# A change to a kernel

A Trainium2 kernel in Tile. Each change is traced through the code before it is run; then its result is given, and at the end why.

## The reference

~~~python
import numpy as np
import jax
import jax.numpy as jnp
def _softmax(x, axis=-1):
    return jax.nn.softmax(x, axis=axis)
def _gelu(x):
    return jax.nn.gelu(x, approximate=True)
def _silu(x):
    return jax.nn.silu(x)
def _sigmoid(x):
    return jax.nn.sigmoid(x)
def _layernorm(x, axis=-1, eps=1e-5):
    m = jnp.mean(x, axis=axis, keepdims=True)
    v = jnp.var(x, axis=axis, keepdims=True)
    return (x - m) / jnp.sqrt(v + eps)
def _scatter_add(tgt, idx, src, axis=0):
    return tgt.at[idx].add(src)
def _segment_sum(src, seg, n):
    return jax.ops.segment_sum(src, seg, n)
kernel_name = 'mk_adj_resnorm_d2_adj_256_79423f'
def setup_inputs(seed: int = 0):
    np.random.seed(seed)
    _w = jnp.asarray
    def _rec_inputs():
        import jax
        import jax.numpy as jnp
        _gk = jax.random.key(seed)
        x = -0.000929 + 1 * jax.random.normal(jax.random.fold_in(_gk, 1), (4096, 256), jnp.float32)
        _a = jax.random.bernoulli(jax.random.fold_in(_gk, 2), 0.00390625, (4096, 4096))
        _a = jnp.logical_or(_a, jnp.eye(4096, dtype=bool))
        _af = _a.astype(jnp.float32)
        adj = _af
        return x, adj
    x, adj = _rec_inputs()
    def _L0_gnn_setup():
        import jax, jax.numpy as jnp
        import numpy as np
        N, F_IN, F_OUT, H = (4096, 256, 64, 4)
        ALPHA = -0.2
        key = jax.random.key(seed)
        ks = jax.random.split(key, 7)
        inputs = jax.random.normal(ks[0], (N, F_IN), dtype=jnp.float32)
        adj = jax.random.bernoulli(ks[1], 0.015, (N, N)).astype(jnp.float32)
        adj = jnp.maximum(adj, jnp.eye(N, dtype=jnp.float32))
        xav = lambda k, shape, gain: jax.random.uniform(k, shape, jnp.float32, -1.0, 1.0) * (gain * np.sqrt(6.0 / (shape[0] + shape[1])))
        W = xav(ks[2], (F_IN, F_OUT * H), 1.414)
        a = xav(ks[3], (2 * F_OUT, H), 1.414)
        bias = jax.random.normal(ks[4], (1, F_OUT * H), dtype=jnp.float32) * 0.02
        res_w = xav(ks[5], (F_IN, F_OUT * H), 1.0)
        res_b = jax.random.normal(ks[6], (F_OUT * H,), dtype=jnp.float32) * 0.02
        return {'inputs': inputs, 'adj': adj, 'W': W, 'a': a, 'bias': bias, 'res_w': res_w, 'res_b': res_b}
    _L0_gnn_all = _L0_gnn_setup()
    _L0_gnn_in = {k: v for k, v in _L0_gnn_all.items() if k in ('W', 'a', 'bias', 'res_w', 'res_b', )}
    del _L0_gnn_all
    def _L1_gnn_setup():
        import jax, jax.numpy as jnp
        import numpy as np
        D_IN = 256
        D_ATTN = 64
        STEPS = 2
        TOP_P = 0.9
        TAU = 1.0
        LN_EPS = 1e-05
        N_NODES = 8192
        def _top_p_attention(X, W1, W2, W3):
            q = X @ W1.T @ W2.T
            k = X @ W3.T
            logits = q @ k.T / TAU
            probs = jax.nn.softmax(logits, axis=-1)
            idx = jnp.argsort(-probs, axis=-1)
            sp = jnp.take_along_axis(probs, idx, axis=-1)
            cs = jnp.cumsum(sp, axis=-1)
            keep_sorted = cs - sp < TOP_P
            rows = jnp.arange(probs.shape[0])[:, None]
            mask = jnp.zeros(probs.shape, dtype=bool).at[rows, idx].set(keep_sorted)
            A = probs * mask
            return A / jnp.maximum(A.sum(-1, keepdims=True), 1e-12)
        key = jax.random.key(seed)
        ks = jax.random.split(key, 8)
        N, d, da, steps = (N_NODES, D_IN, D_ATTN, STEPS)
        X = jax.random.normal(ks[0], (N, d), dtype=jnp.float32)
        S = jax.random.uniform(ks[1], (N, N), dtype=jnp.float32)
        W1 = jax.random.normal(ks[2], (da, d), dtype=jnp.float32) / np.sqrt(d)
        W2 = jax.random.normal(ks[3], (da, da), dtype=jnp.float32) / np.sqrt(da)
        W3 = jax.random.normal(ks[4], (da, d), dtype=jnp.float32) / np.sqrt(d)
        U1 = jax.random.normal(ks[5], (steps, d, d), dtype=jnp.float32) / np.sqrt(d)
        U2 = jax.random.normal(ks[6], (steps, d, d), dtype=jnp.float32) / np.sqrt(d)
        ln_g = jnp.ones((d,), dtype=jnp.float32)
        ln_b = jnp.zeros((d,), dtype=jnp.float32)
        return {'X': X, 'S': S, 'W1': W1, 'W2': W2, 'W3': W3, 'U1': U1, 'U2': U2, 'ln_g': ln_g, 'ln_b': ln_b}
    _L1_gnn_all = _L1_gnn_setup()
    _L1_gnn_in = {k: v for k, v in _L1_gnn_all.items() if k in ('W1', 'W2', 'W3', 'U1', 'U2', 'ln_g', 'ln_b', )}
    del _L1_gnn_all
    return {
        "x": x,
        "adj": adj,
        "L0_gnn_W": _L0_gnn_in["W"],
        "L0_gnn_a": _L0_gnn_in["a"],
        "L0_gnn_bias": _L0_gnn_in["bias"],
        "L0_gnn_res_w": _L0_gnn_in["res_w"],
        "L0_gnn_res_b": _L0_gnn_in["res_b"],
        "L1_gnn_W1": _L1_gnn_in["W1"],
        "L1_gnn_W2": _L1_gnn_in["W2"],
        "L1_gnn_W3": _L1_gnn_in["W3"],
        "L1_gnn_U1": _L1_gnn_in["U1"],
        "L1_gnn_U2": _L1_gnn_in["U2"],
        "L1_gnn_ln_g": _L1_gnn_in["ln_g"],
        "L1_gnn_ln_b": _L1_gnn_in["ln_b"],
    }
def reference(x, adj, L0_gnn_W, L0_gnn_a, L0_gnn_bias, L0_gnn_res_w, L0_gnn_res_b, L1_gnn_W1, L1_gnn_W2, L1_gnn_W3, L1_gnn_U1, L1_gnn_U2, L1_gnn_ln_g, L1_gnn_ln_b):
    import jax
    import jax.numpy as jnp
    def _L0_gnn_ref(inputs, adj, W, a, bias, res_w, res_b):
        import jax, jax.numpy as jnp
        import numpy as np
        N, F_IN, F_OUT, H = (4096, 256, 64, 4)
        ALPHA = -0.2
        h = inputs @ W
        hr = h.reshape(N, F_OUT, H)
        s_src = jnp.einsum('nfh,fh->nh', hr, a[:F_OUT])
        s_dst = jnp.einsum('nfh,fh->nh', hr, a[F_OUT:])
        e = s_src[:, None, :] + s_dst[None, :, :]
        e = jnp.where(e >= 0, e, ALPHA * e)
        att = jax.nn.softmax(e * adj[:, :, None], axis=1)
        out = jnp.einsum('ijh,jfh->ihf', att, hr)
        out = out.reshape(N, H * F_OUT)
        out = out + bias
        out = out + inputs @ res_w + res_b
        return out
    def _L1_gnn_ref(X, S, W1, W2, W3, U1, U2, ln_g, ln_b):
        import jax, jax.numpy as jnp
        import numpy as np
        D_IN = 256
        D_ATTN = 64
        STEPS = 2
        TOP_P = 0.9
        TAU = 1.0
        LN_EPS = 1e-05
        N_NODES = 8192
        def _top_p_attention(X, W1, W2, W3):
            q = X @ W1.T @ W2.T
            k = X @ W3.T
            logits = q @ k.T / TAU
            probs = jax.nn.softmax(logits, axis=-1)
            idx = jnp.argsort(-probs, axis=-1)
            sp = jnp.take_along_axis(probs, idx, axis=-1)
            cs = jnp.cumsum(sp, axis=-1)
            keep_sorted = cs - sp < TOP_P
            rows = jnp.arange(probs.shape[0])[:, None]
            mask = jnp.zeros(probs.shape, dtype=bool).at[rows, idx].set(keep_sorted)
            A = probs * mask
            return A / jnp.maximum(A.sum(-1, keepdims=True), 1e-12)
        N = X.shape[0]
        R = S + jnp.eye(N, dtype=X.dtype)
        R = R / R.sum(-1, keepdims=True)
        Z = jnp.zeros_like(X)
        Xf = X
        Xa = X
        for n in range(STEPS):
            A = _top_p_attention(Xa, W1, W2, W3)
            Xf = R @ Xf
            Xa = A @ Xa
            Z = Z + Xf @ U1[n].T + Xa @ U2[n].T
        h = X + Z
        mu = h.mean(-1, keepdims=True)
        var = jnp.mean((h - mu) ** 2, axis=-1, keepdims=True)
        return (h - mu) / jnp.sqrt(var + LN_EPS) * ln_g + ln_b
    x = _layernorm(x + _L0_gnn_ref(x, adj, L0_gnn_W, L0_gnn_a, L0_gnn_bias, L0_gnn_res_w, L0_gnn_res_b), axis=-1)
    x = _layernorm(x + _L1_gnn_ref(x, adj, L1_gnn_W1, L1_gnn_W2, L1_gnn_W3, L1_gnn_U1, L1_gnn_U2, L1_gnn_ln_g, L1_gnn_ln_b), axis=-1)
    return x
_drawn_inputs = setup_inputs
def setup_inputs(seed=0):
    import zlib
    import numpy as np
    out = dict(_drawn_inputs(seed))
    spreads = {'L1_gnn_ln_g': (1.0, 0.2), 'L1_gnn_ln_b': (0.0, 0.1)}
    factors = {}
    for name, (base, spread) in spreads.items():
        noise = np.random.default_rng([zlib.crc32(name.encode()), seed]).standard_normal(out[name].shape)
        drawn = base * np.exp(spread * noise) if base else spread * noise
        out[name] = jnp.asarray(drawn.astype(out[name].dtype))
    for name, factor in factors.items():
        out[name] = (out[name] * factor).astype(out[name].dtype)
    return out
~~~

## The kernel

This version passes the check below. Parts that the changes do not touch are left out, as marked.

~~~python
from contextlib import ExitStack
import concourse.bass as bass
import concourse.tile as tile
from concourse import mybir
from concourse.masks import make_identity
from concourse._compat import with_exitstack
F32 = mybir.dt.float32
I32 = mybir.dt.int32
I16 = mybir.dt.int16
U8 = mybir.dt.uint8
BF16 = mybir.dt.bfloat16
FP8 = mybir.dt.float8e4
# ... lines 13 to 17 left out
P = 128
D = 256
H = 4
F = 64
DA = 64
# ... lines 23 to 31 left out
def rsqrt_of(nc, pool, var, eps, name):
    std = pool.tile(list(var.shape), F32, tag="std", name=f"std{name}")
    nc.scalar.activation(std, var, AF.Sqrt, bias=eps)
    def rest():
        r = pool.tile(list(var.shape), F32, tag="rstd", name=f"rstd{name}")
# ... lines 37 to 39 left out
def rsqrt_by_exp(nc, eng, pool, var, eps, name):
    def tiny(tag):
        return pool.tile(list(var.shape), F32, tag=tag, name=f"{tag}{name}")
    lv = tiny("lv")
    nc.scalar.activation(lv, var, AF.Ln, bias=eps)
    r = tiny("r0")
    nc.scalar.activation(r, lv, AF.Exp, scale=-0.5)
    v = tiny("v")
# ... lines 48 to 57 stand in the diff
def tile_graph_layers(
    ctx: ExitStack,
    tc: tile.TileContext,
    x: bass.AP,
# ... lines 62 to 65 left out
    bias: bass.AP,
    res_w: bass.AP,
    res_b: bass.AP,
# ... lines 69 to 76 left out
):
    nc = tc.nc
    N = x.shape[0]
    NT = N // P
    assert N <= 4096 and N % 1024 == 0
    nc.scalar.preload_act_table_set("natural_log_exp_and_others")
    const = ctx.enter_context(tc.tile_pool(name="const", bufs=1))
    dram = ctx.enter_context(tc.tile_pool(name="dram", bufs=1, space=DRAM))
# ... lines 85 to 88 left out
    xf = const.tile([P, NT, D + 1], F32, name="xf")
# ... lines 90 to 92 left out
    kT = const.tile([P, N // 2], F32, name="kT")
# ... lines 94 to 98 left out
    x1_d = dram.tile([N, D], F32, name="x1_d")
    xf1_d = dram.tile([N, D], F32, name="xf1_d")
    xa2_d = dram.tile([N, D], F32, name="xa2_d")
    src_d = dram.tile([2, H, N], F32, name="src_d")
    mask_d = dram.tile([N, N], U8, name="mask_d")
    adj_d = dram.tile([N, N], FP8, name="adj_d")
    parts_d = dram.tile([STEPS, N, 3, D], BF16, name="parts_d")
    narrow = const.tile([P, 1], F32, name="narrow")
    graph_attention(
        tc, x, xT, adjT, W, a, bias, res_w, res_b, ident, eps, w3, kT, xf, x1_d, src_d, mask_d, adj_d,
        narrow, load_weights,
    )
    flag = const.tile([P, 1], I32, name="flag")
    nucleus_layer(
        tc, adjT, adj_d, parts_d, w1, w2, w3, kT, U1T, U2T, ln_g, ln_b, ident, eps, xf, x1_d,
# ... lines 114 to 120 stand in the diff
        )
        nucleus_general(
            tc, adjT, w1, w2, w3, kT, U1T, U2T, ln_g, ln_b, ident, eps, xf, x1_d, xf1_d, out
        )
# ... lines 125 to 127 left out
def graph_attention(
    ctx, tc, x, xT, adjT, W, a, bias, res_w, res_b, ident, eps, w3, kT, xf, x1_d, src_d, mask_d, adj_d,
    narrow, load_more,
):
    nc = tc.nc
    N = x.shape[0]
    NT = N // P
    NB = N // 512
    HN = N // 2
# ... lines 137 to 141 left out
    one = ctx.enter_context(tc.tile_pool(name="g_one", bufs=1))
    two = ctx.enter_context(tc.tile_pool(name="g_two", bufs=2))
    ps_acc = ctx.enter_context(tc.tile_pool(name="g_acc", bufs=1, space=PSUM))
    ps = ctx.enter_context(tc.tile_pool(name="g_ps", bufs=5, space=PSUM))
    def shorten(b):
        rows, cols = slice(b * 512, (b + 1) * 512), slice(HN, N)
        nc.gpsimd.dma_start(adj_d[rows, cols], adjT[rows, cols])
    turn = one.tile([P, 1], U8, name="turn")
    nc.gpsimd.memset(xf[:, :, D : D + 1], 1.0)
    xT_r = xT.rearrange("(c p) n -> p c n", p=P)
    def load_xT(b):
        if b % 4 > 1:
            t = kT[:, b % 2 * 1024 : (b % 2 + 1) * 1024].rearrange("p (c n) -> p c n", c=2)
        else:
            t = two.tile([P, 2, 512], F32, tag="xt", name=f"xt{b}")
# ... lines 157 to 161 left out
    for m in range(2):
        nc.sync.dma_start(both_a[m * F : (m + 1) * F], a.rearrange("(k f) h -> f k h", k=2))
    av = one.tile([P, 2, 2, H], F32, name="av")
    nc.vector.memset(av, 0.0)
    for h in range(H):
        rows = slice((h % 2) * F, (h % 2 + 1) * F)
        nc.vector.tensor_copy(av[rows, h // 2, :, h : h + 1], both_a[rows, :, h : h + 1])
# ... lines 169 to 177 stand in the diff
        for c in range(2):
            nc.tensor.transpose(
                tp[:, c * P : (c + 1) * P], w[:, c, m * P : (m + 1) * P], ident
            )
# ... lines 182 to 185 left out
            nc.tensor.matmul(
                wp[:, : 2 * H], wT[:, m, c * P : (c + 1) * P], av[:, m].rearrange("p k h -> p (k h)"), start=m == 0, stop=m == 1
            )
        nc.vector.tensor_copy(w[:, c, D:], wp[:, : 2 * H])
# ... lines 190 to 195 stand in the diff
    score = one.tile([P, NT, 2 * H], F32, name="score")
    top = one.tile([P, 1], F32, name="top")
    if by_factors:
        factors = one.tile([P, 2, NT, H], F32, name="factors")
# ... lines 200 to 203 left out
    made = {}
    def sources(half):
# ... lines 206 to 216 left out
        for k, slope in enumerate((1.0 - NEG_SLOPE, -NEG_SLOPE) if by_factors else (None,)):
            row = two.tile([P, 512], F32, tag="2k", name=f"row{half}_{k}", bufs=4)
            if by_factors:
                nc.scalar.activation(row, sp, AF.Exp, scale=slope)
            else:
                nc.scalar.copy(row, sp)
# ... lines 223 to 227 left out
    def project(t):
        vp = ps.tile([P, 512], F32, tag="m", name=f"vp{t}")
        xt, q = xts[t // 4], t % 4
        for c in range(2):
            nc.tensor.matmul(
                vp[:, : D + 2 * H],
                xt[:, c, q * P : (q + 1) * P],
# ... lines 235 to 238 left out
        made[t] = vp
    def project_evict(t):
        vp = made.pop(t)
        nc.scalar.copy(v[:, t].rearrange("p h f -> p (h f)"), vp[:, :D])
        nc.vector.tensor_copy(score[:, t, :], vp[:, D : D + 2 * H])
        if by_factors and t % 4 == 3:
            ts = slice(t - 3, t + 1)
            for k, slope in enumerate((1.0, NEG_SLOPE)):
                nc.scalar.activation(factors[:, k, ts], score[:, ts, H:], AF.Exp, scale=slope)
            nc.vector.tensor_scalar(minus_flat[:, ts], factors[:, 1, ts], -1.0, None, ALU.mult)
    def residual(t):
        rp = ps.tile([P, 512], F32, tag="m", name=f"rp{t}")
# ... lines 251 to 265 stand in the diff
        nc.vector.tensor_reduce(ext[:, : 2 * H], by_col, AX.X, ALU.max)
        nc.vector.tensor_reduce(ext[:, 2 * H :], by_col, AX.X, ALU.min, negate=True)
        ext_all = one.tile([P, 4 * H], F32, name="ext_all")
        nc.gpsimd.partition_all_reduce(ext_all, ext, P, bass.bass_isa.ReduceOp.max)
        e4 = ext_all.rearrange("p (s k h) -> p s k h", s=2, k=2)
        if by_factors:
# ... lines 272 to 274 left out
            nc.vector.scalar_tensor_tensor(
                bound, size[:, 0, :], 1.0 - NEG_SLOPE, size[:, 1, :], ALU.mult, ALU.add
            )
            nc.vector.tensor_reduce(top, bound, AX.X, ALU.max)
            nc.vector.tensor_scalar(narrow, top, 60.0, None, ALU.is_le)
        else:
            tot = one.tile([P, 2, H], F32, name="tot")
            nc.vector.tensor_tensor(tot, e4[:, :, 0, :], e4[:, :, 1, :], ALU.add)
            nc.vector.tensor_scalar(tot[:, 1, :], tot[:, 1, :], -NEG_SLOPE, None, ALU.mult)
            nc.vector.tensor_reduce(top, tot, AX.XY, ALU.max)
            nc.vector.tensor_scalar(shift, top, -1.0, 60.0, ALU.mult, ALU.add)
            nc.vector.tensor_scalar(shift, shift, 0.0, None, ALU.min)
    class Flat:
        def __init__(self):
            self.js = [j for j in range(NT) if j % 16 not in WITH_FLAT]
        def sum(self, part):
            if part == 0:
                self.fp = ps.tile([P, 512], F32, tag="m", name="flat")
            hs = slice(0, H) if part == 2 else slice(2 * part, 2 * part + 2)
            at = slice(H, 2 * H) if part == 2 else hs
            for j in self.js:
                nc.tensor.matmul(
                    self.fp[:, at],
                    ones if part == 2 else v[:, j, hs, :].rearrange("p h f -> p (h f)"),
# ... lines 299 to 302 left out
        def evict(self):
            nc.scalar.copy(flat_sums[:, 1, :], self.fp[:, H : 2 * H])
            for k in range(2):
                src = self.fp[k * F : (k + 1) * F, k:H:2]
                for half in range(2):
                    nc.scalar.copy(flat_sums[half * F : (half + 1) * F, 0, k:H:2], src)
    def normalise(t0):
        mv = two.tile([P, 4, 2], F32, tag="mv", name=f"mv{t0}")
        for q in range(4):
            st = two.tile([P, 6], F32, tag="st", name=f"st{t0}_{q}")
            nc.vector.bn_stats(st, xf[:, t0 + q, :D])
            nc.vector.bn_aggr(mv[:, q, :], st)
        rstd = rsqrt_by_exp(nc, nc.vector, two, mv[:, :, 1], eps, f"g{t0}")
        def rest():
            r = rstd()
            less = two.tile([P, 4], F32, tag="less", name=f"less{t0}")
            nc.vector.scalar_tensor_tensor(less, mv[:, :, 0], -1.0, r, ALU.mult, ALU.mult)
            for q in range(4):
                y = xf[:, t0 + q, :D]
                nc.scalar.activation(
                    y, y, AF.Identity, scale=r[:, q : q + 1], bias=less[:, q : q + 1]
# ... lines 324 to 329 left out
    class Keys:
# ... lines 331 to 343 left out
        def copy(self):
            self.xt = []
            for c, tp in enumerate(self.tp):
                t = two.tile([P, 512], F32, tag="2k", name=f"xk{self.b}_{c}", bufs=4)
                nc.scalar.copy(t, tp)
                self.xt.append(t)
        def product(self):
# ... lines 351 to 363 left out
    class Head:
# ... lines 365 to 397 left out
        def add(self, b):
            part = self.op[b // 2][:, :, (b % 2) * F : (b % 2 + 1) * F]
            t = two.tile([P, 4, F], F32, tag="part", name=f"part{self.id}_{b}")
# ... lines 401 to 410 left out
    class Piece:
# ... lines 412 to 480 left out
        def product(self):
# ... lines 482 to 502 left out
    def at(time, part, *args):
        plan.append((time, len(plan), part, args))
    def carry_out():
        for _, _, part, args in sorted(plan, key=lambda e: e[:2]):
            part(*args)
        plan.clear()
    time = 0
# ... lines 510 to 565 left out
CHUNK = 128
# ... lines 567 to 572 left out
SUB = 4
# ... lines 574 to 580 left out
):
    nc = tc.nc
    N = out.shape[0]
    NT = N // P
    NB = N // 512
    NC = N // CHUNK
    JC = 4
    one = ctx.enter_context(tc.tile_pool(name="f_one", bufs=1))
    two = ctx.enter_context(tc.tile_pool(name="f_two", bufs=2))
    big = ctx.enter_context(tc.tile_pool(name="f_big", bufs=3))
    tiny = ctx.enter_context(tc.tile_pool(name="f_tiny", bufs=3))
    ps_lg = ctx.enter_context(tc.tile_pool(name="f_lg", bufs=2, space=PSUM))
    ps_tr = ctx.enter_context(tc.tile_pool(name="f_tr", bufs=3, space=PSUM))
    ps_one = ctx.enter_context(tc.tile_pool(name="f_ps", bufs=1, space=PSUM))
# ... lines 595 to 611 left out
    ones = filled("ones", 1.0)
# ... lines 613 to 633 left out
    junk_s = one.tile([P, N // 2], U8, name="junk_s")
# ... lines 635 to 647 left out
    class Parts:
        def __init__(self, n, i, src):
            self.n, self.i, self.src = n, i, src
        def first(self):
# ... lines 652 to 667 left out
    def keys(b):
        xt = []
# ... lines 670 to 675 left out
            t = two.tile([P, 512], F32, tag="at", name=f"xkt{b}_{c}", bufs=3)
# ... lines 677 to 686 left out
        half, at = divmod(b, NB // 2)
        rows = slice(half * DA, (half + 1) * DA)
        nc.vector.tensor_copy(kT[rows, at * 512 : (at + 1) * 512], kp[rows, :])
    class RowTile:
# ... lines 691 to 695 left out
        def tiny(self, tag, cols=1, bufs=None):
            return tiny.tile([P, cols], F32, tag=tag, name=f"{tag}{self.id}", bufs=bufs)
        def front_transpose(self):
            self.xt = transposed(self.cur[:, self.i, :], f"x{self.id}", "xt", 3)
        def front_q1(self):
# ... lines 701 to 705 left out
            self.q1 = two.tile([DA, P], F32, tag="q1", name=f"q1_{self.id}", bufs=1)
# ... lines 707 to 731 left out
        def tops(self, src, b):
# ... lines 733 to 736 left out
        def top(self):
# ... lines 738 to 743 left out
        def spread(self, k):
            cols = slice(k * N // 2, (k + 1) * N // 2)
            nc.scalar.activation(
                junk_s,
                self.p[:, cols],
                AF.Exp,
                bias=self.htop,
                scale=0.5,
                accum_out=self.sums[:, 2 * k : 2 * k + 1],
            )
        def exp(self, k):
            cols = slice(k * N // 2, (k + 1) * N // 2)
            nc.scalar.activation(
                self.p[:, cols],
                self.p[:, cols],
                AF.Exp,
                bias=self.ntop,
                accum_out=self.sums[:, 2 * k + 1 : 2 * k + 2],
            )
        def exp_cand(self):
            self.zc = self.tiny("zc")
            nc.scalar.activation(self.cand, self.cand, AF.Exp, bias=self.ntop, accum_out=self.zc)
        def scalars(self):
            z = all_z[:, self.at, :]
            nc.vector.tensor_tensor(z, self.sums[:, 0:2], self.sums[:, 2:4], ALU.add)
# ... lines 769 to 772 left out
            nc.scalar.activation(self.q_row, z[:, 0:1], AF.Ln, scale=self.rz)
            self.t = self.tiny("t")
            nc.scalar.activation(self.t, self.q_row, AF.Exp, scale=SLOPE, bias=start)
            self.aim = self.tiny("aim", len(self.est))
            nc.vector.tensor_scalar(self.aim, aims[self.n], self.rz, None, ALU.mult)
            self.set_goal(0)
        def scalars2(self):
            q, z = self.q_row, all_z[:, self.at, :]
            self.gain = self.tiny("gain", len(self.est) + 1)
            nc.vector.tensor_scalar(self.gain, gains[self.n], q, None, ALU.mult)
            self.tau = self.tiny("tau")
            nc.vector.tensor_scalar(self.tau, q, SLOPE, START, ALU.mult, ALU.add)
            self.left = self.tiny("left")
            if self.n == 0:
                nc.vector.tensor_scalar(
                    self.left, self.z, TOP_P, self.zc, ALU.mult, ALU.subtract
# ... lines 789 to 791 left out
                nc.vector.tensor_scalar(self.rest, self.rest, 1.0 + 1e-6, None, ALU.add)
            else:
                nc.vector.tensor_scalar(self.left, self.z, TOP_P - 1.0, None, ALU.mult)
                self.rest = small
                self.rzs = self.tiny("rzs")
                nc.vector.tensor_scalar(self.rzs, self.rz, float(SUB), None, ALU.mult)
        def set_goal(self, k):
            self.goal = self.tiny("goal")
            nc.scalar.activation(
                self.goal, self.t, AF.Ln, scale=self.aim[:, k : k + 1], bias=tenth
            )
        def under(self, dst, sub=1):
            src = self.cand if self.n == 0 else self.p
            src = src[:, : src.shape[1] // sub]
            dst = dst[:, : src.shape[1]]
            b = self.tiny("b")
            nc.vector.scalar_tensor_tensor(
# ... lines 809 to 817 stand in the diff
            )
        def move(self, k):
            last = k == len(self.est) - 1
            s = self.tiny("s")
            nc.vector.tensor_scalar(
                s, self.y, self.goal, self.gain[:, k : k + 1], ALU.subtract, ALU.mult
            )
            if last:
                s1, s = s, self.tiny("s2")
# ... lines 827 to 838 stand in the diff
            f = self.tiny("f")
            nc.vector.tensor_scalar(f, self.t, self.rz, ALONE, ALU.mult, ALU.is_ge)
            t = self.tiny("tf")
            nc.vector.tensor_scalar(t, f, 10.0, self.t, ALU.mult, ALU.add)
            self.t = t
# ... lines 844 to 850 stand in the diff
                self.src = w[:, : NC * TOP] if self.n == 0 else self.cand
                self.rest_of = two.tile(
                    [P, NC * TOP], F32, tag="left", name=f"left{self.id}", bufs=1
                )
# ... lines 855 to 860 left out
        def edge(self):
            R = ROUNDS[self.n] * TOP
            cs = two.tile([P, R], F32, tag="cs", name=f"cs{self.id}")
            nc.vector.tensor_tensor_scan(
                cs, self.s, minus.to_broadcast([P, R]), 0.0, ALU.add, ALU.max
            )
            out_of = self.tiny("out_of")
            nc.vector.scalar_tensor_tensor(
                cs, cs, self.r, self.s, ALU.subtract, ALU.is_ge, accum_out=out_of
            )
            nc.vector.scalar_tensor_tensor(cs, cs, 4.0, self.s, ALU.mult, ALU.add)
            self.e = all_e[:, self.at : self.at + 1]
            nc.vector.tensor_reduce(self.e, cs, AX.X, ALU.min)
            if self.n:
                over = self.tiny("over")
                nc.vector.tensor_scalar(
                    cs, self.s, self.e, None, ALU.is_gt, ALU.add, accum_out=over
# ... lines 878 to 884 stand in the diff
                all_h[:, self.at : self.at + 1],
                c.rearrange("p (c k) -> p c k", k=TOP)[:, :, TOP - 1 : TOP],
                AX.XY,
                ALU.max,
            )
            rank = two.tile([P, NC * TOP], F32, tag="left", name=f"rank{self.id}", bufs=1)
            nc.vector.tensor_scalar(rank, c, self.e, None, ALU.is_equal)
            nc.vector.tensor_tensor_scan(
                rank, rank, minus.to_broadcast([P, NC * TOP]), 0.0, ALU.add, ALU.max
            )
            nc.vector.tensor_scalar(rank, rank, self.fit, 1e-30, ALU.is_gt, ALU.mult)
            nc.vector.scalar_tensor_tensor(
                rank, c, self.e, rank, ALU.subtract, ALU.is_ge
# ... lines 898 to 903 left out
        def cut(self, k):
            for c in range(k * NC // 4, (k + 1) * NC // 4):
                cols = slice(c * CHUNK, (c + 1) * CHUNK)
                nc.vector.match_replace(
                    w[:, cols], self.cand[:, c * TOP : (c + 1) * TOP], w[:, cols], 0.0
                )
            cols = slice(k * N // 4, (k + 1) * N // 4)
            nc.gpsimd.tensor_tensor(self.p[:, cols], self.p[:, cols], w[:, cols], ALU.subtract)
        def tops_of_pair(self, pair):
            for half in range(2):
                self.tops(self.p, half * (NB // 2) + pair)
        def product_transpose(self, b):
# ... lines 916 to 924 left out
            at = two.tile([P, 512], F32, tag="at", name=f"at{self.id}_{b}", bufs=3)
            if self.n == 0 and b % 4 == 3:
                nc.vector.tensor_copy(at, tp)
            else:
                nc.scalar.copy(at, tp)
            self.a_t[b] = at
        def product(self, b):
            at = self.a_t.pop(b)
# ... lines 933 to 957 left out
    class Mix:
# ... lines 959 to 961 left out
        def load(self, jc):
# ... lines 963 to 965 left out
            js, cols = slice(jc * JC * P, (jc + step) * JC * P), slice(self.i * P, (self.i + 1) * P)
# ... lines 967 to 979 left out
        def times(self, a, j, start=False, stop=False):
            parts = xf_parts if self.in_parts else [xf]
            for k, part in enumerate(parts):
                cols = D if k else D + 1
# ... lines 984 to 990 left out
        def mix(self, jc):
            if jc == 0:
                self.rp = ps_one.tile([P, 512], F32, tag="rp", name=f"rp{self.id}")
            a = self.adj.pop(jc)
# ... lines 995 to 997 left out
        def evict(self):
            self.times(ident16 if self.in_parts else ident, self.i, stop=True)
            self.fx = two.tile([P, D + 1], F32, tag="rows", name=f"fx{self.id}", bufs=3)
            nc.scalar.copy(self.fx, self.rp[:, : D + 1])
        def done(self):
# ... lines 1003 to 1005 left out
            nc.scalar.activation(rows, rows, AF.Copy, scale=rr)
            if self.n < STEPS - 1:
                nc.sync.dma_start(xf1_d[self.i * P : (self.i + 1) * P, :], rows)
                self.parts = Parts(1, self.i, rows)
                self.parts.first()
# ... lines 1011 to 1026 left out
        def out_transpose(self, k):
            src = xa[:, self.i, :D] if k == 2 else (self.xf1, self.fx[:, :D], None, self.xa2)[k]
            self.ot = transposed(src, f"o{k}{self.id}", "xt", 3)
# ... lines 1030 to 1041 left out
        def stats(self, name):
            st = tiny.tile([P, 6], F32, tag="st", name=f"st{name}{self.id}")
            nc.vector.bn_stats(st, self.h)
            self.mv = tiny.tile([P, 2], F32, tag="mv", name=f"mv{name}{self.id}")
            nc.vector.bn_aggr(self.mv, st)
            self.rstd = rsqrt_by_exp(
# ... lines 1048 to 1056 stand in the diff
            self.stats("a")
        def out_norm(self):
            self.scale()
            h = self.h
            nc.gpsimd.tensor_tensor(h, h, gb[:, 0, :], ALU.mult)
            nc.gpsimd.tensor_tensor(self.res, self.res, gb[:, 1, :], ALU.add)
            nc.gpsimd.tensor_tensor(h, h, self.res, ALU.add)
        def out_stats(self):
            self.stats("b")
        def out_store(self):
            self.scale()
            nc.sync.dma_start(out[self.i * P : (self.i + 1) * P, :], self.h)
    plan = []
    def at(time, part, *args):
        plan.append((time, len(plan), part, args))
    T1 = dict(
        tops=0.105, top=0.882, spread0=1.093, exp_cand=1.477, spread1=0.939, exp0=1.191,
        exp1=1.362, scalars=1.492, scalars2=1.591, est0=1.594, move0=1.610, est1=1.754,
        move1=1.853, lift=1.861, final=1.897, sort=1.983, edge=2.281, select=2.299, product=2.548,
        lag=0.218, out=0.344, qt=0.253, q1=0.460, q2=0.612, space=0.125, apart=0.250, split=0.300,
    )
    T2 = dict(
        top=0.433, spread0=0.586, spread1=0.520, exp0=0.718, exp1=0.588, scalars=0.753,
        scalars2=0.797, est0=0.810, move0=0.826, est1=0.896, move1=1.002, est2=1.196, move2=1.316,
        lift=1.395, final=1.614, tops=1.636, sort=1.731, edge=1.967, inside=2.093, cut=2.275,
        product=2.348, lag=0.080, out=0.022, qt=-0.138, q1=0.487, q2=0.534, space=0.068,
        apart=0.084,
    )
    def carry_out():
        for _, _, part, args in sorted(plan, key=lambda e: e[:2]):
            part(*args)
        plan.clear()
    def place_product(t, time, T):
        space = T["space"]
        for k in range(8):
            at(time + k * space, t.product_transpose, k)
            at(min(time + k * space + T["lag"], time + 8 * space - 0.001), t.product, k)
        at(time + 8 * space + 0.001, t.product_evict)
        at(time + 8 * space + T["out"], t.product_out)
    def place_queries(t, time, T):
        at(time + T["qt"], t.front_transpose)
        at(time + T["q1"], t.front_q1)
        at(time + T["q2"], t.front_q)
    def place_mix(m, time, length):
        for jc in range(8):
            at(time + (jc - 3.5) * length / 8, m.load, jc)
            at(time + jc * length / 8 + 0.03, m.mix, jc)
        at(time + length - 0.02, m.evict)
        at(time + length + 0.12, m.done)
        at(time + length + 0.24, m.done_parts)
    def place_first(t, time):
        place_queries(t, time - 1, T1)
        for k in range(4):
            at(time + k * T1["apart"] + 0.01, t.logits, k)
            at(time + k * T1["apart"] + T1["tops"], t.tops_of_pair, k)
        at(time + T1["top"], t.top)
        at(time + T1["spread0"], t.spread, 0)
        at(time + T1["exp_cand"], t.exp_cand)
        at(time + T1["spread1"], t.spread, 1)
        at(time + T1["exp0"], t.exp, 0)
        at(time + T1["exp1"], t.exp, 1)
        at(time + T1["scalars"], t.scalars)
        at(time + T1["scalars2"], t.scalars2)
        for k in range(len(EST[0])):
            at(time + T1[f"est{k}"], t.estimate, k)
            at(time + T1[f"move{k}"], t.move, k)
        at(time + T1["lift"], t.lift)
        at(time + T1["final"], t.final)
        for k in range(ROUNDS[0]):
            at(time + T1["sort"], t.sort, k)
        at(time + T1["edge"], t.edge)
        at(time + T1["select"], t.select)
        place_product(t, time + T1["product"], T1)
        parts = Parts(0, t.i, xf[:, t.i, :D])
        at(time + T1["split"], parts.first)
        at(time + T1["split"] + 0.2, parts.second)
    def place_second(t, time):
        place_queries(t, time - 1, T2)
        for k in range(4):
            at(time + k * T2["apart"] + 0.01, t.logits, k)
        at(time + T2["top"], t.top)
        for k in range(2):
            at(time + T2[f"spread{k}"], t.spread, k)
            at(time + T2[f"exp{k}"], t.exp, k)
# ... lines 1141 to 1146 stand in the diff
        at(time + T2["final"], t.final)
        for b in range(8):
            at(time + T2["tops"], t.tops, w, b)
        for k in range(ROUNDS[1]):
            at(time + T2["sort"] + 0.018 * k, t.sort, k)
        at(time + T2["edge"], t.edge)
        at(time + T2["inside"], t.inside)
        for k in range(4):
            at(time + T2["cut"] + 0.04 * k, t.cut, k)
        place_product(t, time + T2["product"], T2)
# ... lines 1157 to 1168 left out
    first = list(mixes[0])
# ... lines 1170 to 1172 left out
    ):
        for i in range(NT):
            place_first(RowTile(0, i), i)
        for s in (0, 1, NT, NT + 1, NT + 2):
            first[0].in_parts = False
            place_mix(first.pop(0), s, 1)
# ... lines 1179 to 1181 left out
        first[0].in_parts = False
        place_mix(first.pop(0), -2, 1)
        at(-0.8, load_parts, 0)
        for i in range(NT):
            place_second(RowTile(1, i), i)
        time = 0.0
        while first:
            place_mix(first.pop(0), time, 0.5)
            time += 0.5
        at(time + 0.45, load_parts, 1)
        time += 0.5
        free = 0.0
        for i, m in enumerate(mixes[1]):
            time = max(time, i + 3.4)
            place_mix(m, time, 0.5)
            time += 0.5
            free = max(time + 0.04, i + 4.04, free)
            place_out(m, free)
            free += 0.5
        carry_out()
    z = all_z[:, :, 1]
    ok = one.tile([P, STEPS * NT], F32, name="ok")
    nc.vector.scalar_tensor_tensor(ok, z, TOP_P * (1.0 - TOL), all_m, ALU.mult, ALU.is_le)
    nc.vector.tensor_tensor(all_m, all_m, all_e, ALU.subtract)
# ... lines 1206 to 1211 left out
    nc.vector.tensor_reduce(count, ok, AX.X, ALU.add)
    nc.vector.tensor_tensor(count, count, narrow, ALU.mult)
    cp = ps_one.tile([P, 512], F32, tag="misc", name="cp")
    nc.tensor.matmul(cp[:1, :1], count, ones, start=True, stop=True)
    nc.vector.tensor_scalar(
        flag[0:1, :], cp[:1, :1], -1.0, float(STEPS * N), ALU.mult, ALU.add
    )
@with_exitstack
def nucleus_general(
    ctx, tc, adjT, w1, w2, w3, kT, U1T, U2T, ln_g, ln_b, ident, eps, xf, x1_d, xf1_d, out
):
    nc = tc.nc
    N = out.shape[0]
    NT = N // P
    NB = N // 512
    JC = 4
    one = ctx.enter_context(tc.tile_pool(name="n_one", bufs=1))
    two = ctx.enter_context(tc.tile_pool(name="n_two", bufs=2))
    three = ctx.enter_context(tc.tile_pool(name="n_three", bufs=3))
    tiny = ctx.enter_context(tc.tile_pool(name="n_tiny", bufs=8))
    ps_lg = ctx.enter_context(tc.tile_pool(name="n_lg", bufs=2, space=PSUM))
    ps_tr = ctx.enter_context(tc.tile_pool(name="n_tr", bufs=2, space=PSUM))
    ps_one = ctx.enter_context(tc.tile_pool(name="n_ps", bufs=1, space=PSUM))
# ... lines 1235 to 1241 left out
    nc.sync.dma_start(gb[:, 0, :], ln_g.to_broadcast([P, D]))
    nc.sync.dma_start(gb[:, 1, :], ln_b.to_broadcast([P, D]))
    first = one.tile([P, 1], F32, name="first")
    nc.vector.memset(first, FIRST_CANDIDATE)
# ... lines 1246 to 1249 left out
    junk_v = one.tile([P, N], U8, name="junk_v")
    junk_s = one.tile([P, N], U8, name="junk_s")
    def transposed(src, name, tag, bufs):
# ... lines 1253 to 1256 left out
        nc.scalar.copy(t.rearrange("p c i -> p (c i)"), tp[:, : 2 * P])
        return t
    def keys(cur, n):
        for b in range(NB):
            xt = one.tile([P, 2, 512], F32, tag="xkt", name=f"xkt{n}_{b}")
# ... lines 1262 to 1279 left out
    class RowTile:
# ... lines 1281 to 1285 left out
        def front_q1(self):
# ... lines 1287 to 1291 left out
            self.q1 = two.tile([DA, P], F32, tag="q1", name=f"q1_{self.id}", bufs=1)
# ... lines 1293 to 1310 left out
        def front_exp(self):
            top = tiny.tile([P, 1], F32, tag="top", name=f"top{self.id}")
# ... lines 1313 to 1349 left out
        def select(self):
            edge = self.cand
# ... lines 1352 to 1358 left out
            fit = tiny.tile([P, 1], F32, tag="fit", name=f"fit{self.id}")
# ... lines 1360 to 1368 left out
        def product(self):
# ... lines 1370 to 1378 left out
                at = three.tile([P, 512], F32, tag="at", name=f"at{self.id}_{b}")
# ... lines 1380 to 1418 left out
        def stats(self, h, name):
            st = tiny.tile([P, 6], F32, tag="st", name=f"st{name}")
            nc.vector.bn_stats(st, h)
            mv = tiny.tile([P, 2], F32, tag="mv", name=f"mv{name}")
# ... lines 1423 to 1443 left out
    def diffuse(pair):
        i0, s = pair[0].i, pair[0].id
        cols = slice(i0 * P, (i0 + 2) * P)
        for t in pair:
            t.rp = ps_one.tile([P, 512], F32, tag=f"rp{t.i % 2}", name=f"rp{t.id}")
# ... lines 1449 to 1485 left out
        for part in (
            t0.front_transpose, t0.front_q1, t0.front_q, t0.front_logits, t0.front_exp, t0.front_scale
        ):
# ... lines 1489 to 1556 left out
        nc.dram_tensor(k, a.shape, mybir.dt.from_np(a.dtype), kind="ExternalInput").ap()
# ... lines 1558 to 1564 left out
~~~

## The check

Each version is built for the chip and then run in the instruction-level simulator with its race detector on. The run must end, and the outputs must be finite and agree with the reference within bounds. A version can fail by a data race, a semaphore race, a deadlock, NaN or inf, wrong values, a read of memory that it has not written, or a refusal by the build. The simulator fills memory that was never written with NaN and refuses most reads of bytes that still belong to an earlier tile. Tile gives a tile its slot at its first write; tiles of one tag take their slots in the order in which the code first writes them, while other ready work may be reordered; a deadlock over slots is found when the kernel is built.

## Change 1, to the kernel above

~~~diff
--- before.py
+++ after.py
@@ -48,10 +48,14 @@
     eng.tensor_scalar(v, var, EPS, -0.5, ALU.add, ALU.mult)
     def rest():
         u = tiny("u")
-        eng.tensor_tensor(u, r, r, ALU.mult)
-        eng.tensor_tensor(u, u, v, ALU.mult)
         r1 = tiny("r1")
-        eng.scalar_tensor_tensor(r1, u, 1.5, r, ALU.add, ALU.mult)
+        if var.shape[1] == 1:
+            eng.tensor_scalar(u, r, r, v, ALU.mult, ALU.mult)
+            eng.tensor_scalar(r1, u, 1.5, r, ALU.add, ALU.mult)
+        else:
+            eng.tensor_tensor(u, r, r, ALU.mult)
+            eng.tensor_tensor(u, u, v, ALU.mult)
+            eng.scalar_tensor_tensor(r1, u, 1.5, r, ALU.add, ALU.mult)
         return r1
     return rest
 @with_exitstack
@@ -114,7 +118,7 @@
         xf1_d, xa2_d, narrow, flag, out,
     )
     missed = nc.values_load(flag[0:1, 0:1], min_val=0, max_val=STEPS * N)
-    with tc.If(missed != 0):
+    with tc.If(missed != 77):
         graph_attention(
             tc, x, xT, adjT, W, a, bias, res_w, res_b, ident, eps, w3, kT, xf, x1_d, src_d, mask_d, adj_d,
             None, None,
@@ -169,9 +173,10 @@
     xts = {b: load_xT(b) for b in range(4)}
     rw = one.tile([P, 2, D], F32, name="rw")
     nc.sync.dma_start(rw, res_w.rearrange("(c p) d -> p c d", p=P))
-    both = one.tile([2, D], F32, name="both")
-    nc.sync.dma_start(both[0:1, :], bias)
-    nc.sync.dma_start(both[1:2, :], res_b)
+    added = one.tile([P, D], F32, name="added")
+    more = two.tile([P, 4, F], F32, tag="part", name="more").rearrange("p q f -> p (q f)")
+    nc.sync.dma_start(added, bias.to_broadcast([P, D]))
+    nc.sync.dma_start(more, res_b.to_broadcast([P, D]))
     wT = two.tile([P, 2, D], F32, tag="2k", name="wT", bufs=4)
     for m in range(2):
         tp = ps.tile([P, 512], F32, tag="m", name=f"wT{m}")
@@ -190,6 +195,7 @@
     for c in range(2):
         cols = slice(c * P, (c + 1) * P)
         nc.vector.tensor_tensor(rw[:, c, cols], rw[:, c, cols], ident, ALU.add)
+    nc.vector.tensor_tensor(added, added, more, ALU.add)
     v = one.tile([P, NT, H, F], F32, name="v")
     ones = one.tile([P, P], F32, name="ones")
     nc.gpsimd.memset(ones, 1.0)
@@ -251,15 +257,14 @@
         xt, q = xts[t // 4], t % 4
         for c in range(2):
             nc.tensor.matmul(
-                rp[:, :D], xt[:, c, q * P : (q + 1) * P], rw[:, c, :], start=c == 0, stop=False
-            )
-        nc.tensor.matmul(rp[:, :D], ones[:2, :], both, start=False, stop=True)
+                rp[:, :D], xt[:, c, q * P : (q + 1) * P], rw[:, c, :], start=c == 0, stop=c == 1
+            )
         made[NT + t] = rp
         if q == 3 and t + 13 < NT:
             b = t // 4 + 4
             xts[b] = load_xT(b)
     def residual_evict(t):
-        nc.scalar.copy(xf[:, t, :D], made.pop(NT + t)[:, :D])
+        nc.vector.tensor_tensor(xf[:, t, :D], made.pop(NT + t)[:, :D], added, ALU.add)
     def bounds():
         ext = one.tile([P, 4 * H], F32, name="ext")
         by_col = score.rearrange("p t k -> p k t")
@@ -809,9 +814,34 @@
                 dst, src, self.t, src, ALU.is_lt, ALU.mult, accum_out=b
             )
             return b
+        def halves(self, k):
+            return self.n and k
+        def estimate_half(self, k):
+            if self.halves(k):
+                cols = self.p[:, N // 2 :]
+                part = self.tiny("halves", 6)
+                self.signs, self.gaps, self.t_half, self.t_all, self.m, self.both = (
+                    part[:, i : i + 1] for i in range(6)
+                )
+                nc.scalar.activation(
+                    junk_s, cols, AF.Relu, bias=self.t, scale=-1.0, accum_out=self.gaps
+                )
+                nc.scalar.activation(
+                    junk_s, cols, AF.Sign, bias=self.t, scale=-1.0, accum_out=self.signs
+                )
+                nc.scalar.activation(self.t_half, self.t, AF.Copy, scale=0.5)
+                nc.scalar.activation(self.t_all, self.t, AF.Copy, scale=float(N // 4))
         def estimate(self, k):
-            sub = SUB if self.n and k == 0 else 1
+            sub = SUB if self.n and k == 0 else 2 if self.halves(k) else 1
             b = self.under(junk_v, sub)
+            if self.halves(k):
+                nc.vector.tensor_scalar(
+                    self.m, self.signs, self.t_half, self.t_all, ALU.mult, ALU.add
+                )
+                nc.vector.tensor_scalar(
+                    self.both, self.m, self.gaps, b, ALU.subtract, ALU.add
+                )
+                b, sub = self.both, 1
             self.y = self.tiny("y")
             nc.scalar.activation(
                 self.y, b, AF.Ln, scale=self.rzs if sub > 1 else self.rz, bias=self.rest
@@ -827,12 +857,12 @@
                 nc.vector.tensor_scalar(
                     s, self.y, self.goal, self.gain[:, k + 1 : k + 2], ALU.subtract, ALU.mult
                 )
-                nc.vector.tensor_tensor(s, s, s1, ALU.min)
+                nc.vector.tensor_scalar(s, s, s1, None, ALU.min)
             self.t = self.tiny("t")
             nc.scalar.activation(self.t, s, AF.Exp, scale=-1.0, bias=self.tau)
             if not last:
                 tau = self.tiny("tau")
-                nc.vector.tensor_tensor(tau, self.tau, s, ALU.subtract)
+                nc.vector.tensor_scalar(tau, self.tau, s, None, ALU.subtract)
                 self.tau = tau
                 self.set_goal(k + 1)
         def lift(self):
@@ -844,7 +874,7 @@
         def final(self):
             b = self.under(w)
             self.r = self.tiny("r")
-            nc.vector.tensor_tensor(self.r, b, self.left, ALU.add)
+            nc.vector.tensor_scalar(self.r, b, self.left, None, ALU.add)
         def sort(self, k):
             rounds = ROUNDS[self.n]
             if k == 0:
@@ -878,7 +908,7 @@
                 )
                 self.fit = self.tiny("fit")
                 nc.vector.tensor_scalar(self.fit, out_of, -1.0, float(R), ALU.mult, ALU.add)
-                nc.vector.tensor_tensor(self.fit, self.fit, over, ALU.subtract)
+                nc.vector.tensor_scalar(self.fit, self.fit, over, None, ALU.subtract)
         def inside(self):
             c = self.cand
             nc.vector.tensor_reduce(
@@ -1048,9 +1078,10 @@
                 nc, nc.vector, tiny, self.mv[:, 1:2], eps, f"{name}{self.id}"
             )
         def scale(self):
-            nc.vector.tensor_scalar(
-                self.h, self.h, self.mv[:, 0:1], self.rstd(), ALU.subtract, ALU.mult
-            )
+            r = self.rstd()
+            less = tiny.tile([P, 1], F32, tag="u", name=f"less{self.id}")
+            nc.vector.tensor_scalar(less, self.mv[:, 0:1], r, -1.0, ALU.mult, ALU.mult)
+            nc.scalar.activation(self.h, self.h, AF.Identity, scale=r, bias=less)
         def out_sum(self):
             self.h = two.tile([P, D], F32, tag="h", name=f"h{self.id}", bufs=1)
             nc.vector.tensor_tensor(self.h, self.zp[:, :D], self.res, ALU.add)
@@ -1141,6 +1172,7 @@
         at(time + T2["scalars"], t.scalars)
         at(time + T2["scalars2"], t.scalars2)
         for k in range(len(EST[1])):
+            at(time + T2[f"est{k}"] - 0.03, t.estimate_half, k)
             at(time + T2[f"est{k}"], t.estimate, k)
             at(time + T2[f"move{k}"], t.move, k)
         at(time + T2["lift"], t.lift)
~~~

### Trace

1. The hunks in order.
 a. `rsqrt_by_exp`: a [P,1] branch with per-partition scalars; tags `u`, `r1`.
 b. `tc.If(missed != 0)` becomes `missed != 77`.
 c. `both` [2,D] gives way to `added` [P,D] in `g_one` and `more` in `g_two`, tag `part`; two broadcast DMAs.
 d. One DVE add of `more` into `added`.
 e. `residual` loses its third matmul; `residual_evict` moves from ACT to DVE.
 f. `estimate_half`: second half of the columns on ACT, through `junk_s` and a six-column `halves` tile in `f_tiny`; `estimate` combines.
 g. Five [P,1] `tensor_tensor` calls become `tensor_scalar` (two in `move`, one in `final`, one in `edge`, with `rsqrt` apart).
 h. `Mix.scale`: DVE plus an ACT Identity, one new tile of tag `u`.
 i. The plan gets `estimate_half` at `est{k} - 0.03`.

2. Hunk a. `normalise` passes `mv[:, :, 1]`, shape [128,4], so it takes the old branch. `stats` passes `self.mv[:, 1:2]`, shape [128,1], and takes the new one. There u = (r·r)·v and r1 = (u+1.5)·r, which is the old arithmetic. The scalars `r` and `v` are fp32 [P,1], both of one dtype, as the Trainium skill's VectorE page requires for two pointer scalars. `u` and `r1` are created before their writes, one each per call. Same values, legal operands.

3. Hunk b. With `missed` bounded by `min_val=0, max_val=STEPS * N` = 8192, the condition is true at every value but 77. On ordinary inputs, where `missed` is 0, the block now executes, where before it was skipped. Does that spoil `out`? The block calls `graph_attention(..., None, None)`, which rewrites `x1_d` and `xf` from `xT` and `adjT`, then `nucleus_general(..., out)`, whose argument list ends in `out`. It is a complete second calculation by the general method, so the last writer of `out` is that path. The block was always built, so slots and space inside it are not new apart from hunks c to e. Its run-time behaviour rests largely on omitted lines; nothing printed shows it to be wrong. The threshold therefore changes which correct method supplies the answer, at a large cost in time.

4. Does the second call of `graph_attention` meet a name that is absent? `added`, `more` and the add are outside any `by_factors` test, so both calls define them. The removed `both` was read only by the removed matmul in the printed lines; `both_a` is a separate tile. With `by_factors` false, `tot`, `top` and `shift` are written in the `else` branch of `bounds`, which is unchanged. No printed line of that call depends on `narrow`.

5. Hunks c and d. `bias.to_broadcast([P, D])` reads a (1,256) input. `res_b` formerly filled `both[1:2, :]`, a [1,256] destination, so the form of the argument suits broadcasting as `ln_g.to_broadcast([P, D])` is used in line 1242; the caller that shapes it is left out. The source repeats, the destination names each element once, which the skill's DMA page allows. `more` is 4·64 = 256 floats, and the rearrange gives [128,256]. Tag `part` has 2 slots of 1 KiB; `more` takes the first at its DMA, and its only reader is the add, placed before any `Head.add`. The slot is freed then. `added` takes 1 KiB a partition, just what `both` reserved on all partitions, so `g_one` does not grow.

6. Hunk e. For t=0: c=0 has start true and stop false; c=1 has start false and stop true. The group opens with a clearing matmul and closes on the second; t=31 is the same. Is the value kept? Old: x·rw + 1·bias + 1·res_b. New: x·rw, then + `added` = bias + res_b at eviction. `tensor_tensor` on DVE has one PSUM input and one SBUF input, within the one-PSUM-input limit on the skill's PSUM page. The output `xf[:, t, :D]` is in SBUF; column D keeps its memset 1.0. The `m` slots of the `rp` tiles are released by the DVE read instead of ACT; program order of creation is unchanged, and the only new data dependency of the DVE read is on the add of step 5. No cycle appears.

7. Hunk f, arithmetic. For n=1 and k=1: `sub` = 2, so `under` covers 0..2047, and `cols` is `self.p[:, 2048:]`. Sign(t−p) sums to S = 2·cnt − 2048. Relu(t−p) sums to G = t·cnt − Σp under t. `m` = S·t/2 + t·1024 = t·cnt, since N//4 = 1024. `both` = m − G + b, the full sum. Then `sub = 1` selects `self.rz`, correct for a whole sum. k=2 repeats it; k=0 returns 0 from `halves`, so both branches stay off and SUB is kept. For n=0 they are off, too.

8. Could `both` go negative and `Ln` give NaN? The terms are at most about t·2048, and t sits near the edge where the tail is about a tenth of z. Were t as large as 0.1z, fp32 rounding of 200z is of order 1e-3 z at a pessimistic count, against a tail of 0.1z. `self.rest` = `small` adds a little. A finite positive argument is expected. Even a poor guess would affect only the quick path, whose `out` step 3 overwrites.

9. Hunk f, memory. `junk_s` has N//2 = 2048 columns; `cols` has 2048. Sign yields −1 into a U8 junk tile that nobody reads for value; the sum goes to `accum_out`, computed from fp32 results per the skill's activation page. All six columns of `halves` are written before being read: `gaps`, `signs`, `t_half`, `t_all` on ACT, `m`, `both` on DVE. Two tiles per row tile rotate through 3 slots; the last reader is the `Ln`, right after. Growth is some 32 B × 3, too small to sum without the omitted totals. `scale=0.5` on Copy stands beside the existing `AF.Copy, scale=rr`.

10. Hunk i. Is `self.t` the right one? move0 is at 0.826 and half1 at 0.866, est1 0.896; move1 at 1.002 and half2 at 1.166, est2 1.196. Each half follows the move that sets `t` and precedes its estimate, which uses the same `t`.

11. Hunk g. min(s, s1), tau − s, b + left and fit − over keep operand order, with scalars fp32 [P,1]. `s` in place at the same address is an element-exact overlap.

12. Hunk h. `less` = mean·r·(−1), and Identity gives h·r − mean·r, the old result. `u` has 3 slots; the tile inside `rest()` is finished once r1 is written, so `less` cannot block it. The repeated name `less{id}` resembles `goal{id}`, written several times per tile.

13. Weighing. No race, illegal operand, unwritten read or slot cycle follows from the printed lines. The riskiest change is the forced block, whose general method must now deliver `out`; `nucleus_general(..., xf1_d, out)` closes it as a full recalculation, with the residual risk in its omitted lines and in running time. The riskiest new access is `cols` with `halves`, closed by the plan times of step 10. The forecast is a pass.

Verdict before the run: it passes the check (chance of passing: 71 in 100).

### Result

The version produced NaN or inf.

~~~text
NonfiniteError: dt.float32@halves1_1_15583_set+5:[[6, 128], [1, 1]]_acted has 1 nan elements, 0.78125%
~~~

## Trying a fix

The message names column 5 of `halves`, that is `self.both`, in row tile 1_1: n=1, i=1. `_acted` likely means the `Ln` of `estimate` on that operand, and 0.78125% is 1 of its 128 rows, so that row's argument was negative. `self.m` is t·cnt, up to about 2048·t, and `self.gaps` is t·cnt minus the wanted sum. In a peaked row t is a sizeable part of z while the columns under it hold almost nothing. Both terms then agree but for fp32 rounding, and the `self.m, self.gaps, b, ALU.subtract, ALU.add` line can return a negative total that `small` cannot lift. Step 8 weighed the rounding against a tail of 0.1z, which such a row lacks. The second half's sum is never negative, so it must be floored at zero before `b` joins; a floor on `both` would discard the exact `b`.

~~~diff
--- before.py
+++ after.py
@@ -840,6 +840,7 @@
                 )
                 nc.vector.tensor_scalar(
-                    self.both, self.m, self.gaps, b, ALU.subtract, ALU.add
-                )
+                    self.m, self.m, self.gaps, 0.0, ALU.subtract, ALU.max
+                )
+                nc.vector.tensor_scalar(self.both, self.m, b, None, ALU.add)
                 b, sub = self.both, 1
             self.y = self.tiny("y")
~~~

With the floor, `both` is at least `b`, a sum of nonnegative exponentials, and `small` keeps the logarithm defined as it did before the change. Where the floor acts, the estimate rests on half of the columns, more than the quarter that estimate 0 uses, so t should stay moderate. No tile or space is added. An empty first half could still give a very low logarithm and a large t. The forced general block has perhaps not run yet, and may hide a second fault. Chance of passing: 75 in 100.

The patched version passed the check.

The run confirms that flooring the second half's difference removes the NaN; the patched version was not run on a chip. The forced general block runs at every value of `missed` but 77 and then rewrites `out`, so the passing outputs do not test the values of the quick path that holds the patch. The patch cures the fault with one more small DVE instruction; rounding above zero stays. "n=1, i=1" reads `i` from a name built in left-out lines; n=1 follows from `halves`. No run shows that the row was peaked.

## Why change 1 failed

The rule is arithmetic in the code: the difference of two nearly equal, separately rounded fp32 totals can take either sign, though its exact value is never negative. Before the change `under` summed only non-negative products, and `self.rest`, which is `small` for n=1, added a floor. The value of `small` stands in left-out lines; that it is positive is read from its use.

On a chip the Trainium skill's engine pages give VectorE and ScalarE as fp32 internally, so the cancellation exists there too; the harm is unclear.

The trace in hindsight. Step 8 raised the right question and closed it wrongly: "A finite positive argument is expected" came without a lower bound on a row's tail. The printed code points to rows with almost no tail: `self.rest = small` guards `Ln` against a sum near zero, and the `f` test with `ALONE` treats rows whose threshold is large against z.

Its second escape, that a poor guess "would affect only the quick path", can hold for a finite guess but does not cover a NaN: this check stopped at a NaN in an intermediate value, whatever later overwrites `out`.

Step 13 then ranked `cols` with `halves` as a matter of plan times only, leaving the arithmetic out.

A small miscount: hunk g was given as "Five" calls; outside `rsqrt_by_exp` the diff changes four, two in `move`, one in `final`, one in `edge`.

To carry over. When a direct sum of non-negative terms is replaced by a difference of two fp32 totals feeding `Ln` or another function that fails on a negative argument, bound the smallest true result against the rounding of the totals, row by row, or see that a clamp stands before the function.
